# A change to a kernel

A Trainium2 kernel in Tile for eight cores. Each change is traced through the code before it is run; then its result is given, and at the end why.

## The inputs

From the reference program:

~~~python
kernel_name = 'mk_conv_seq_d2_conv_nchw256_cc1be4'
~~~

The reference program's inputs, by name, type and shape, before any split over the cores:

~~~text
x: bfloat16 [32, 256, 32, 32]
L0_conv_Wg: bfloat16 [128, 256]
L0_conv_bg: bfloat16 [128]
L0_conv_Wth: bfloat16 [128, 256]
L0_conv_bth: bfloat16 [128]
L0_conv_Wph: bfloat16 [128, 256]
L0_conv_bph: bfloat16 [128]
L0_conv_Ww: bfloat16 [256, 128]
L0_conv_bw: bfloat16 [256]
L0_conv_gamma: bfloat16 [256]
L0_conv_beta: bfloat16 [256]
L1_conv_weights: bfloat16 [256, 256, 3, 3]
L1_conv_gamma: bfloat16 [256]
L1_conv_beta: bfloat16 [256]
~~~

## The kernel

This version passes the check below. Parts that the changes do not touch are left out, as marked.

~~~python
import math
import ml_dtypes
import numpy as np
from concourse import bass, mybir
from concourse.libnrt import (
    PhysicalAddress,
    get_dma_mask_from_physical,
    logical_to_physical_core_id,
)
BF16 = mybir.dt.bfloat16
F16 = mybir.dt.float16
F32 = mybir.dt.float32
AF = mybir.ActivationFunctionType
ALU = mybir.AluOpType
ET = mybir.EngineType
AX = mybir.AxisListType
GROUPS = [list(range(8))]
J = 4
HW = 1024
PW = 34
EPS = 1e-5
G = 4
DIRECT = 2
NPIX = 32 * HW
O_X = 0
O_U = 16384
O_YP = 28672
O_ZZ = 36864
O_REC = 53248
O_P = 36864
O_TH = 69632
O_PH = 73728
O_G = 77824
O_YN = 84064
O_SGN = 90112
O_HS = 99328
O_UP = 108544
O_RAW = 117760
O_A = 127232
O_WY = 136576
O_V = 153664
O_YC = 153664
O_ZERO = 157760
def input_shard_spec():
    return {"x": (("core_a", "core_b", "hbm"), None, None, None)}
def kernel(tc, ins, outs):
# ... lines 47 to 51 left out
    with (
        tc.sbuf_pool(name="misc", bufs=1) as misc,
        tc.sbuf_pool(name="main", bufs=1) as main,
    ):
        xall = main.tile([128, J, 2, HW], BF16, name="x", offset=O_X)
        xt = [xall[:, j] for j in range(J)]
        wsm = misc.tile([128, 3, 256], BF16, name="wsm")
        ww = misc.tile([128, 2, 128], BF16, name="ww")
        identb = misc.tile([128, 128], BF16, name="identb")
        identh = misc.tile([128, 128], F16, name="identh")
        vecb = misc.tile([128, 16], BF16, name="vecb")
        vec = misc.tile([128, 16], F32, name="vec")
        raw = [main.tile([128, 2304], BF16, name=f"raw{h}", offset=O_RAW + h * 4608) for h in range(2)]
        def xview(j):
            return x_in[j].rearrange("(k p) h w -> p k (h w)", p=128)
        nc.scalar.dma_start(out=identb[:], in_=identb_d[:, :])
        for i, n in enumerate(("L0_conv_Wth", "L0_conv_Wph")):
            nc.scalar.dma_start(out=wsm[:, i, :], in_=ins[n][:, :])
        for k in range(2):
            nc.sync.dma_start(out=xt[0][:, k, :], in_=xview(0)[:, k, :])
        nc.sync.dma_start(out=wsm[:, 2, :], in_=ins["L0_conv_Wg"][:, :])
        with nc.allow_non_contiguous_dma("small vectors"):
            nc.gpsimd.dma_start(out=vecb[:, 0:1], in_=ins["L0_conv_bth"].rearrange("(p o) -> p o", o=1))
        nc.scalar.dma_start(out=ww[:], in_=ins["L0_conv_Ww"].rearrange("(k p) c -> p k c", p=128))
        nc.sync.dma_start(out=xt[1], in_=xview(1))
        wv = ins["L1_conv_weights"].rearrange("(k p) i a b -> k p (i a b)", p=128)
        for h in range(2):
            nc.sync.dma_start(out=raw[h][:], in_=wv[h])
        nc.sync.dma_start(out=xt[2], in_=xview(2))
        nc.sync.dma_start(out=xt[3], in_=xview(3))
        with nc.allow_non_contiguous_dma("small vectors"):
            for c, n in ((4, "L0_conv_gamma"), (6, "L0_conv_beta")):
                nc.sync.dma_start(out=vecb[:, c : c + 2], in_=ins[n].rearrange("(k p) -> p k", p=128))
            for c, n in ((8, "L1_conv_gamma"), (12, "L1_conv_beta")):
                for half in range(2):
                    nc.sync.dma_start(
                        out=vecb[half * 64 : half * 64 + 64, c : c + 4], in_=ins[n].rearrange("(g p) -> p g", p=64)
                    )
        nc.vector.tensor_copy(identh[:], identb[:])
        mhalf = misc.tile([128, 2], F32, name="mhalf")
        nc.gpsimd.memset(mhalf[:], -0.5)
        st1 = misc.tile([128, 2, 9, 6], F32, name="st1")
        mv1 = misc.tile([128, 2, 2], F32, name="mv1")
        rcv1 = misc.tile([128, 8, 4], F32, name="rcv1")
        gl1 = misc.tile([128, 2, 2], F32, name="gl1")
        s1 = misc.tile([128, 2], F32, name="s1")
        t1 = misc.tile([128, 2], F32, name="t1")
        tmp1 = misc.tile([128, 2], F32, name="tmp1")
        nm1 = misc.tile([128, 2], F32, name="nm1")
        asum = misc.tile([128, 2], F32, name="asum")
        asp = misc.tile([128, 2, 2], F32, name="asp")
        asg = misc.tile([128, 4], F32, name="asg")
        en = misc.tile([128, 4], F32, name="en")
        acc = misc.tile([128, G, 15], F32, name="acc")
        nc.gpsimd.memset(acc[:], 0.0)
        rsall = misc.tile([128, J, 8, 1], F32, name="rsall")
        inr = misc.tile([128, 2], F32, name="inr")
        inrb = misc.tile([128, 2], BF16, name="inrb")
        ones = misc.tile([128, 1], BF16, name="ones")
        flag = misc.tile([1, 1], mybir.dt.int32, name="flag")
        nc.gpsimd.memset(ones[:], 1.0)
        W1 = misc.tile([128, 2, 3, 64], BF16, name="W1")
        wT = misc.tile([128, 6, 128], BF16, name="wT")
        wwT = misc.tile([128, 2, 128], BF16, name="wwT")
        wyall = main.tile([128, J, 2, HW], F16, name="wy", offset=O_WY)
        wy = [wyall[:, j] for j in range(J)]
        U = main.tile([128, 2, 12, 256], BF16, name="U", offset=O_U)
        sgn = [main.tile([128, 9, 256], BF16, name=f"sgn{h}", offset=O_SGN + h * 4608) for h in range(2)]
        up = [main.tile([128, 2, 3, 256], BF16, name=f"up{h}", offset=O_UP + h * 3072) for h in range(2)]
        e02 = main.tile([128, 2, 3, 256], BF16, name="e02", offset=O_UP + 6144)
        def sign_weights(h, part):
            isl = slice(part * 128, part * 128 + 128)
            nc.scalar.activation(
                sgn[h][:, :, isl].rearrange("p t i -> p i t"),
                raw[h][:].rearrange("p (i t) -> p i t", t=9)[:, isl], AF.Sign,
            )
        def abs_weights(h, part):
            nc.vector.tensor_reduce(
                asp[:, h, part : part + 1], raw[h][:, part * 1152 : part * 1152 + 1152], AX.X, ALU.add,
                apply_absolute_value=True,
            )
            if part == 1:
                nc.vector.tensor_tensor(asum[:, h : h + 1], asp[:, h, 0:1], asp[:, h, 1:2], ALU.add)
        def prep_weights(h):
            nc.gpsimd.tensor_tensor(e02[:, h], sgn[h][:, 0:3], sgn[h][:, 6:9], ALU.add)
            nc.gpsimd.tensor_tensor(up[h][:, 0], e02[:, h], sgn[h][:, 3:6], ALU.add)
            nc.gpsimd.tensor_tensor(up[h][:, 1], e02[:, h], sgn[h][:, 3:6], ALU.subtract)
        def utrans(ps_tile, h, k, grp, eng):
            pt = ps_tile()
            for e in range(6):
                kk, kx = grp * 2 + e // 3, e % 3
                isl = slice(k * 128, (k + 1) * 128)
                if kk == 0:
                    src = sgn[h][:, kx, isl]
                elif kk == 3:
                    src = sgn[h][:, 6 + kx, isl]
                else:
                    src = up[h][:, kk - 1, kx, isl]
                nc.tensor.transpose(pt[:, e * 128 : (e + 1) * 128], src, identb[:])
            if eng is not None:
                evacuate_u(pt, h, k, grp, eng)
        def evacuate_u(pt, h, k, grp, eng):
            for half in range(2):
                e = grp * 6 + half * 3
                dst = U[:, k, e : e + 3, h * 128 : (h + 1) * 128]
                srcp = pt[:, half * 384 : half * 384 + 384].rearrange("p (e o) -> p e o", o=128)
                sc = 0.5 if half != grp else 1.0
                if eng == "v":
                    nc.vector.tensor_scalar_mul(dst, srcp, sc)
                else:
                    nc.scalar.activation(dst, srcp, AF.Copy, scale=sc)
        def w1trans(ps_tile):
            pt = ps_tile(BF16, 1024)
            for k in range(2):
                for kx in range(3):
                    e = k * 3 + kx
                    nc.tensor.transpose(
                        pt[:, e * 64 : e * 64 + 64], sgn[0][0:64, 3 + kx, k * 128 : (k + 1) * 128], identb[0:64, 0:64]
                    )
            nc.vector.tensor_copy(W1[:].rearrange("p a b c -> p (a b c)"), pt[:, :384])
        with tc.psum_pool(name="psA", bufs=1) as psA:
            def mm(dtype=F32, n=512):
                return psA.tile([128, n], dtype, name="mm", tag="mm", bufs=4)
            zero = main.tile([128, 512], BF16, name="zero", offset=O_ZERO)
            nc.vector.memset(zero[:], 0.0)
            def warm(n):
                ps = mm()
                for _ in range(n):
                    nc.tensor.matmul(ps[:], zero[:, :128], zero[:], start=True, stop=True)
            th, ph, gT, P, yn = {}, {}, {}, {}, {}
            def wtrans():
                pw = mm(BF16, 1024)
                for i in range(3):
                    for k in range(2):
                        q = i * 2 + k
                        nc.tensor.transpose(
                            pw[:, q * 128 : (q + 1) * 128], wsm[:, i, k * 128 : (k + 1) * 128], identb[:]
                        )
                nc.vector.tensor_copy(wT[:].rearrange("p a b -> p (a b)"), pw[:, :768])
            def wwtrans():
                pw = mm(BF16, 1024)
                for k in range(2):
                    nc.tensor.transpose(pw[:, k * 128 : (k + 1) * 128], ww[:, k, :], identb[:])
                nc.vector.tensor_copy(wwT[:].rearrange("p a b -> p (a b)"), pw[:, :256])
            pending = []
            def later(evacuate, wait=True):
                if wait:
                    pending.append(evacuate)
                else:
                    evacuate()
            def project(j, wi, n):
                d = ph if wi else th
                if n == 0:
                    o = (O_PH if wi else O_TH) + j % 2 * 2048
                    d[j] = main.tile([128, HW], F16, name=f"{'ph' if wi else 'th'}{j}", offset=o)
                ps = mm()
                for k in range(2):
                    nc.tensor.matmul(
                        ps[:], wT[:, wi * 2 + k, :], xt[j][:, k, n * 512 : (n + 1) * 512],
                        start=(k == 0), stop=(k == 1),
                    )
                dsl = d[j][:, n * 512 : (n + 1) * 512]
                if wi == 0 and j != 1 and j + n != 1:
                    later(lambda: nc.scalar.activation(dsl, ps[:], AF.Identity, bias=vec[:, 0:1]), j > 1)
                elif wi == 0:
                    nc.vector.tensor_scalar_add(dsl, ps[:], vec[:, 0:1])
                else:
                    nc.vector.tensor_copy(dsl, ps[:])
            def project_g(j, q):
                if q == 0:
                    gT[j] = main.tile([128, 8, 129], F16, name=f"g{j}", offset=O_G + j % 3 * 2080)
                    nc.gpsimd.memset(gT[j][:, :, 128:129], 1.0)
                ps = mm()
                for t in range(4):
                    m = q * 4 + t
                    for k in range(2):
                        nc.tensor.matmul(
                            ps[:, t * 128 : (t + 1) * 128], xt[j][:, k, m * 128 : (m + 1) * 128], wT[:, 4 + k, :],
                            start=(k == 0), stop=(k == 1),
                        )
# ... lines 232 to 234 left out
            def qkv(j):
                return [
                    lambda: project(j, 1, 0), lambda: project(j, 0, 0), lambda: project(j, 0, 1),
                    lambda: project(j, 1, 1), lambda: project_g(j, 0), lambda: project_g(j, 1),
                ]
            def ftile(j, m):
                if m == 0:
                    P[j] = main.tile([128, 8, HW], F16, name=f"P{j}", offset=O_P + (j % 2) * 16384)
                ps = psA.tile([128, HW], F32, name="f", tag="f", bufs=2)
                for n in range(2):
                    nc.tensor.matmul(
                        ps[:, n * 512 : (n + 1) * 512], ph[j][:, m * 128 : (m + 1) * 128],
                        th[j][:, n * 512 : (n + 1) * 512], start=True, stop=True,
                    )
                nc.scalar.activation(P[j][:, m, :], ps[:], AF.Exp)
            ypsum = {}
            def ytile(j, t):
                if t == 0:
                    yn[j] = main.tile([128, 8, 128], F16, name=f"yn{j}", offset=O_YN + (j % 2) * 2048)
# ... lines 254 to 274 left out
            def ytrans(j, n, tiles=range(4), eng="v"):
                a, b = tiles[0] * 128, tiles[-1] * 128 + 128
                pt = mm(F16, 1024)
                for t in tiles:
                    nc.tensor.transpose(pt[:, t * 128 : (t + 1) * 128], yn[j][:, n * 4 + t, :], identh[:])
                if tiles[0] == 0:
                    yc[j, n] = main.tile([128, 512], F16, name=f"yc{j}{n}", offset=O_YC + (j * 2 + n) % 4 * 1024)
                if eng == "v":
                    nc.vector.tensor_copy(yc[j, n][:, a:b], pt[:, a:b])
                else:
                    nc.scalar.copy(yc[j, n][:, a:b], pt[:, a:b])
            def wyout(j, n):
                for h in range(2):
                    ps = mm()
                    nc.tensor.matmul(ps[:], wwT[:, h, :], yc[j, n][:], start=True, stop=True)
                    nc.vector.bn_stats(st1[:, h, j * 2 + n, :], ps[:])
                    later(lambda h=h, ps=ps: nc.scalar.copy(wy[j][:, h, n * 512 : (n + 1) * 512], ps[:]))
            def fbank(dtype=F32, n=HW):
                return psA.tile([128, n], dtype, name="f", tag="f", bufs=2)
# ... lines 294 to 300 left out
                def stats(h):
                    nc.vector.bn_stats(st1[:, h, slot, :], part[h])
                    if w == 512:
                        nc.scalar.copy(wy[j][:, h, n * 512 : n * 512 + 512], part[h])
                    elif h == 1:
                        nc.scalar.copy(
                            wy[j][:, :, n * 512 + a : n * 512 + b], ps[0].rearrange("p (h c) -> p h c", h=2))
                return lambda: stats(0), lambda: stats(1)
            def in_range():
                r = rsall[:].rearrange("p a b c -> p (a b c)")
                junk = misc.tile([128, J * 8], BF16, name="junk")
                nc.vector.tensor_scalar(
                    junk[:], r, 1.0 / 60000.0, 0.0, ALU.is_ge, ALU.add, accum_out=inr[:, 0:1])
                nc.vector.tensor_scalar(
                    junk[:], r, 1.0 / 64.0, 0.0, ALU.is_le, ALU.add, accum_out=inr[:, 1:2])
            def count_flag(ps):
                for c in range(2):
                    nc.tensor.matmul(ps[0:1, 0:1], inrb[:, c : c + 1], ones[:], start=(c == 0), stop=(c == 1))
            def set_flag(ps):
                nc.vector.tensor_scalar(flag[:], ps[0:1, 0:1], float(2 * 128 * J * 8), None, ALU.not_equal)
            def shift1(k):
                nc.vector.scalar_tensor_tensor(
                    t1[:, k : k + 1], nm1[:, k : k + 1], s1[:, k : k + 1], vec[:, 6 + k : 7 + k], ALU.mult, ALU.add
                )
            def local_stats():
                for h in range(2):
                    nc.vector.bn_aggr(mv1[:, h, :], st1[:, h, :, :].rearrange("p a b -> p (a b)"))
                nc.vector.tensor_tensor(tmp1[:], mv1[:, :, 0], mv1[:, :, 0], ALU.mult)
                nc.vector.tensor_tensor(mv1[:, :, 1], tmp1[:], mv1[:, :, 1], ALU.add)
            def unsafe():
                return nc.values_load(flag[:], min_val=0, max_val=1) != 0
            def safe_attention(scratch, scores):
                o = 158784
                thf = main.tile([128, HW], F32, name="thf", offset=o)
                phf = main.tile([128, HW], F32, name="phf", offset=o + 4096)
                Ps = main.tile([128, HW], F16, name="Ps", offset=o + 8192)
                PT = main.tile([128, 8, 128], F16, name="PT", offset=o + 10240)
                gs = main.tile([128, 8, 128], F16, name="gs", offset=o + 12288)
                ys = main.tile([128, HW], F16, name="ys", offset=o + 14336)
                ycs = main.tile([128, 512], F16, name="ycs", offset=o + 16384)
                xs = main.tile([128, 2, HW], BF16, name="xs", offset=o + 17408)
                tht = main.tile([128, 128], F32, name="tht", offset=o + 21504)
                mx = misc.tile([128, 3], F32, name="mx")
# ... lines 344 to 349 left out
                with tc.For_i(0, J) as j:
# ... lines 351 to 389 left out
                    for n in range(2):
                        for t in range(4):
                            q = n * 4 + t
                            nc.tensor.transpose(
                                p0h[:, t * 128 : (t + 1) * 128], ys[:, q * 128 : (q + 1) * 128], identh[:]
                            )
                        nc.vector.tensor_copy(ycs[:], p0h[:, :512])
                        for h in range(2):
                            nc.tensor.matmul(p1, wwT[:, h, :], ycs[:], start=True, stop=True)
                            nc.vector.bn_stats(stf[:, h, bass.ds(j * 12 + n * 6, 6)], p1)
                            if n == 1:
# ... lines 401 to 403 left out
            with tc.manual_schedule(engines={ET.PE, ET.Activation, ET.DVE}):
# ... lines 405 to 412 left out
                for m in range(8):
                    ftile(0, m)
                    for piece in fill[: 2 if m < 2 else 1]:
                        piece()
                    fill = fill[2 if m < 2 else 1 :]
                abs_weights(0, 0)
                assert not fill
                for j in range(J - 1):
                    fill = {t: [] for t in range(8)}
# ... lines 422 to 461 left out
                ytile(j, 5)
                ytrans(j, 0, eng="s")
                ytile(j, 6)
                ytile(j, 7)
                ytrans(j, 1, (0, 1), eng="s")
                late = wyout_late(j, 0, 0, 512)
                in_range()
                u0 = mm(BF16, 1024)
                utrans(lambda: u0, 1, 0, 0, None)
                ytrans(j, 1, (2, 3), eng="s")
                evacuate_u(u0, 1, 0, 0, "s")
                for piece in late:
# ... lines 474 to 491 left out
                idle = mm()
                nc.tensor.matmul(idle[:], zero[:, :128], zero[:], start=True, stop=True)
                with tc.If(unsafe(), preferred_fallthrough_block=False):
                    safe_attention(scratch, scores)
# ... lines 496 to 498 left out
                for _ in range(11):
                    nc.tensor.matmul(idle[:], zero[:, :128], zero[:], start=True, stop=True)
            nc.vector.tensor_copy(vec[:, 4:16], vecb[:, 4:16])
            nc.vector.tensor_scalar_mul(vec[:, 4:6], vec[:, 4:6], math.sqrt(8.0))
            nc.vector.tensor_scalar_mul(vec[:, 8:12], vec[:, 8:12], math.sqrt(NPIX))
            with tc.collective(replica_groups=GROUPS, shared_outs=[rcv1[:]], sems=48) as cc:
                inc = cc.remote_dma_broadcast_einops(
                    rcv1[:], mv1[:].rearrange("p a b -> p (a b)"), remote_sem=cc.sems[0], repeat="R p f -> S p R f"
                )
                cc.wait_inc(cc.sems[0], inc, acquire=[rcv1[:]])
            with nc.allow_non_contiguous_dma("small vectors"):
                for half in range(2):
                    for q in range(2):
                        nc.sync.dma_start(
                            out=asg[half * 64 : half * 64 + 64, q::2], in_=asum[q * 64 : q * 64 + 64, :]
                        )
            nc.gpsimd.tensor_scalar_mul(asg[:], asg[:], 1.0 / (2304.0 * math.sqrt(EPS * NPIX)))
            nc.gpsimd.tensor_tensor(asg[:], asg[:], asg[:], ALU.mult)
            with tc.manual_schedule(engines={ET.DVE}):
                nc.vector.tensor_reduce(
                    gl1[:].rearrange("p a b -> p (a b)"), rcv1[:].rearrange("p r f -> p f r"), AX.X, ALU.add
                )
                nc.vector.scalar_tensor_tensor(
                    tmp1[:], gl1[:, :, 0], -0.125, gl1[:, :, 0], ALU.mult, ALU.mult
                )
                nc.vector.tensor_tensor(tmp1[:], tmp1[:], gl1[:, :, 1], ALU.add)
                nc.vector.tensor_scalar(tmp1[:], tmp1[:], 0.0, 8.0 * EPS, ALU.max, ALU.add)
                nc.gpsimd.tensor_tensor(tmp1[:], tmp1[:], mhalf[:], ALU.pow)
                nc.vector.tensor_scalar_mul(nm1[:], gl1[:, :, 0], -0.125)
                nc.vector.tensor_copy(wwT[0:1, 0, 0:1], identb[0:1, 0:1])
                nc.vector.tensor_tensor(s1[:], tmp1[:], vec[:, 4:6], ALU.mult)
                shift1(0)
        V = {}
        at = {}
        for j in range(J):
            for k in range(2):
                o = (O_A if j < 2 else O_RAW) + (j % 2 * 2 + k) * 2336
                at[j, k] = main.tile([128, PW * PW], BF16, name=f"a{j}{k}", offset=o)
                nc.gpsimd.memset(at[j, k][:], 0.0)
        rec = main.tile([128, 12, 7, 512], BF16, name="rec", offset=O_REC)
        zz = main.tile([128, G, J, 512], BF16, name="zz", offset=O_ZZ)
        with tc.psum_pool(name="psB", bufs=1) as psB:
            def bank():
                return psB.tile([128, 512], F32, name="M", tag="M", bufs=8)
            def aview(j, k):
                return at[j, k][:].rearrange("p (h w) -> p h w", w=PW)
            vt = {}
            def normalise(j, k):
                slot = (j * 2 + k) % 3
                if slot == 2:
                    vt[j, k] = misc.tile([128, HW], F16, name="vt", tag="vt", bufs=1)
                else:
                    o = O_YP + 4096 + slot * 2048
                    vt[j, k] = main.tile([128, HW], F16, name=f"vt{j}{k}", offset=o)
                if (j, k) == (0, 0):
                    nc.vector.tensor_scalar(
                        vt[j, k][:, :512], wy[j][:, k, :512], s1[:, 0:1], t1[:, 0:1], ALU.mult, ALU.add)
                    nc.scalar.activation(
                        vt[j, k][:, 512:], wy[j][:, k, 512:], AF.Identity, bias=t1[:, 0:1], scale=s1[:, 0:1])
                else:
                    nc.vector.tensor_scalar(
                        vt[j, k][:], wy[j][:, k, :], s1[:, k : k + 1], t1[:, k : k + 1], ALU.mult, ALU.add)
            def residual(j, k):
                av = aview(j, k)
                pieces = 2 if (j, k) == (0, 0) else 1
                rows = 32 // pieces
                for p in range(pieces):
                    csl = slice(p * rows * 32, (p + 1) * rows * 32)
                    z = xt[j][:, k, csl]
                    nc.vector.tensor_tensor(z, vt[j, k][:, csl], z, ALU.add)
                    nc.scalar.activation(
                        av[:, 1 + p * rows : 1 + (p + 1) * rows, 1:33], z.rearrange("p (h w) -> p h w", w=32), AF.Sign)
                for half in range(2):
                    for q in range(2):
                        nc.sync.dma_start(
                            out=zz[half * 64 : half * 64 + 64, k * 2 + q, j, :],
                            in_=xt[j][q * 64 : q * 64 + 64, k, half * 512 : half * 512 + 512],
                        )
            def wino_in(j, k, parts=range(4)):
                if k == 0 and 1 in parts:
                    V[j] = main.tile([128, 2, 4, 16, PW], BF16, name=f"V{j}", offset=O_V + j * 8704)
                a = aview(j, k)
                d = [a[:, i : i + 31 : 2, :] for i in range(4)]
                ops = (
                    (1, nc.vector, d[1], d[2], ALU.add), (2, nc.vector, d[2], d[1], ALU.subtract),
                    (0, nc.vector, d[0], d[2], ALU.subtract), (3, nc.gpsimd, d[1], d[3], ALU.subtract),
                )
                for c, eng, p, q, op in ops:
                    if c in parts:
                        eng.tensor_tensor(V[j][:, k, c], p, q, op)
            def ypt(g, j):
                return main.tile([128, 512], F16, name=f"yp{g}{j}", offset=O_YP + (g % 2) * 4096 + j * 1024)
            yp = {}
            def conv_direct(g, j):
                assert g == 0
                ps = bank()
                i = 0
                for k in range(2):
                    a = aview(j, k)
                    for ky in range(3):
                        for kx in range(3):
                            w = W1[:, k, kx, :] if ky == 1 else U[:, k, (9 if ky else 0) + kx, 0:64]
                            for half in range(2):
                                nc.tensor.matmul(
                                    ps[half * 64 : half * 64 + 64, :], w,
                                    a[:, half * 16 + ky : half * 16 + ky + 16, kx : kx + 32],
                                    start=(i == 0), stop=(i == 17), tile_position=(0, 64 * half),
                                )
                            i += 1
                y = yp[g, j] = ypt(g, j)
                nc.scalar.activation(y[:], ps[:], AF.Copy, accum_out=acc[:, g, 2 * j : 2 * j + 1])
                sq = misc.tile([128, 512], F16, name="sq", tag="sq", bufs=1)
                nc.scalar.activation(sq[:], ps[:], AF.Square, accum_out=acc[:, g, 8 + j : 9 + j])
            M, c1 = {}, {}
            def conv_pe(g, j):
                for pair in ((1, 2), (0, 3)):
                    ps = bank()
                    for o, kk in enumerate(pair):
                        M[g, j, kk] = ps[:, o * 256 : o * 256 + 256]
                        i = 0
                        for k in range(2):
                            for kx in range(3):
                                for half in range(2):
                                    nc.tensor.matmul(
                                        ps[half * 64 : half * 64 + 64, o * 256 : o * 256 + 256],
                                        U[:, k, kk * 3 + kx, g * 64 : g * 64 + 64],
                                        V[j][:, k, kk, half * 8 : half * 8 + 8, kx : kx + 32],
                                        start=(i == 0), stop=(i == 5), tile_position=(0, 64 * half),
                                    )
                                i += 1
                    if pair == (1, 2):
                        c1[g, j] = misc.tile([128, 512], F16, name="c1", tag="c1", bufs=3)
                        nc.scalar.copy(c1[g, j][:], ps[:])
            def conv_out(g, j):
                c = c1[g, j]
                ca = misc.tile([128, 512], F16, name="ca", tag="ca", bufs=1)
                y = yp[g, j] = ypt(g, j)
                yv = y[:].rearrange("p (t r w) -> p t r w", r=2, w=32)
                def r8(ap):
                    return ap.rearrange("p (t w) -> p t w", w=32)
                nc.vector.tensor_tensor(ca[:, :256], c[:, :256], c[:, 256:], ALU.add)
                nc.vector.tensor_tensor(ca[:, 256:], c[:, :256], c[:, 256:], ALU.subtract)
                nc.vector.scalar_tensor_tensor(
                    yv[:, :, 0, :], r8(ca[:, :256]), 0.0, r8(M[g, j, 0]), ALU.add, ALU.add,
                    accum_out=acc[:, g, 2 * j : 2 * j + 1],
                )
                nc.vector.scalar_tensor_tensor(
                    yv[:, :, 1, :], r8(ca[:, 256:]), 0.0, r8(M[g, j, 3]), ALU.add, ALU.subtract,
                    accum_out=acc[:, g, 2 * j + 1 : 2 * j + 2],
                )
                if j == J - 1:
                    sqv = misc.tile([128, 8, 32], F16, name="sqv", tag="sqv", bufs=1)
                    nc.vector.scalar_tensor_tensor(
                        sqv[:], yv[:, :, 1, :], 1.0, yv[:, :, 1, :], ALU.mult, ALU.mult, accum_out=acc[:, g, 14:15])
                    sq = misc.tile([128, 256], F16, name="sq", tag="sqh", bufs=1)
                    nc.scalar.activation(
                        sq[:].rearrange("p (t w) -> p t w", w=32), yv[:, :, 0, :], AF.Square,
                        accum_out=acc[:, g, 8 + j : 9 + j])
                else:
                    sq = misc.tile([128, 512], F16, name="sq", tag="sq", bufs=1)
                    nc.scalar.activation(sq[:], y[:], AF.Square, accum_out=acc[:, g, 8 + j : 9 + j])
            phase = tc.manual_schedule(engines={ET.PE, ET.Activation, ET.DVE, ET.Pool})
            phase.__enter__()
            halves = [(j, k) for j in range(J) for k in range(2)]
            normalise(0, 0)
            shift1(1)
            residual(0, 0)
            normalise(0, 1)
            for i in range(1, 6):
                normalise(*halves[i + 1])
                residual(*halves[i])
            conv_direct(0, 0)
            nc.vector.reciprocal(en[:], asg[:])
            normalise(3, 1)
            residual(3, 0)
            residual(3, 1)
            for d in range(2):
                nc.gpsimd.tensor_scalar_mul(acc[:, :, 12 + d], en[:], 1.0 / 32)
            conv_direct(0, 1)
            for j in (2, 3, 0):
                wino_in(j, 0)
                wino_in(j, 1)
            conv_pe(0, 2)
            conv_pe(0, 3)
            conv_out(0, 2)
            wino_in(1, 0, (1, 2, 3))
            conv_out(0, 3)
            wino_in(1, 0, (0,))
            wino_in(1, 1)
            for g in range(G):
                rcv2 = misc.tile([128, 2, 8, 15], F32, name=f"rcv2{g}")
                gl2 = misc.tile([128, 2], F32, name=f"gl2{g}")
                tm2 = misc.tile([128, 2], F32, name=f"tm2{g}")
                s2 = misc.tile([128, 1], F32, name=f"s2{g}")
                t2 = misc.tile([128, 1], F32, name=f"t2{g}")
                slots = [(g * 4 + j) % 12 for j in range(J)]
                with tc.collective(
                    replica_groups=GROUPS, shared_outs=[rcv2[:]], sems=1, stream="stats"
                ) as cc:
                    inc = 0
                    for dst in range(2):
                        for src in range(2):
                            inc += cc.remote_dma_broadcast_einops(
                                rcv2[dst * 64 : dst * 64 + 64, src], acc[src * 64 : src * 64 + 64, g, :],
                                remote_sem=cc.sems[0], repeat="R p f -> S p R f",
                            )
                    cc.wait_inc(cc.sems[0], inc, acquire=[rcv2[:]])
                with tc.collective(
                    replica_groups=GROUPS, shared_outs=[rec[:, s] for s in slots], sems=2 * J + 2, stream=f"ship{g % 2}",
                    alternate_barrier_sems=True,
                ) as cc:
                    if g + 1 < G:
                        conv_pe(g + 1, 0)
                    nc.vector.tensor_reduce(
                        gl2[:, 0:1], rcv2[:, :, :, 0:8].rearrange("p a r f -> p (a r) f"), AX.XY, ALU.add
                    )
                    nc.vector.tensor_reduce(
                        gl2[:, 1:2], rcv2[:, :, :, 8:15].rearrange("p a r f -> p (a r) f"), AX.XY, ALU.add
                    )
                    nc.vector.scalar_tensor_tensor(
                        tm2[:, 1:2], gl2[:, 0:1], -1.0 / NPIX, gl2[:, 0:1], ALU.mult, ALU.mult
                    )
                    nc.vector.tensor_scalar(
                        tm2[:, 1:2], tm2[:, 1:2], gl2[:, 1:2], en[:, g : g + 1], ALU.add, ALU.max)
                    nc.gpsimd.tensor_tensor(tm2[:, 1:2], tm2[:, 1:2], mhalf[:, 0:1], ALU.pow)
                    nc.vector.tensor_scalar_mul(tm2[:, 0:1], gl2[:, 0:1], -1.0 / NPIX)
                    nc.vector.tensor_tensor(s2[:], tm2[:, 1:2], vec[:, 8 + g : 9 + g], ALU.mult)
                    nc.vector.scalar_tensor_tensor(
                        t2[:], tm2[:, 0:1], s2[:], vec[:, 12 + g : 13 + g], ALU.mult, ALU.add
                    )
                    for j in range(J):
                        vb = misc.tile([128, 512], BF16, name="vb", tag="vb", bufs=3)
                        if j % 2 == 0:
                            nc.vector.tensor_scalar(vb[:], yp[g, j][:], s2[:], t2[:], ALU.mult, ALU.add)
                        else:
                            nc.scalar.activation(vb[:], yp[g, j][:], AF.Identity, bias=t2[:], scale=s2[:])
                        o = zz[:, g, j, :]
                        nc.vector.tensor_tensor(o, vb[:], o, ALU.add)
                    ship(tc, cc, out, zz, rec, slots, g)
                if g + 1 < G:
                    for j in range(J):
                        if j + 1 < J:
                            conv_pe(g + 1, j + 1)
                        conv_out(g + 1, j)
            phase.__exit__(None, None, None)
def ship(tc, cc, out, zz, rec, slots, g):
    nc = tc.nc
    csl = slice(g * 64, (g + 1) * 64)
    for arm in tc.SwitchCoreId([ET.Pool, ET.SP], n=128):
        r = arm.logical % 8
        base = arm.logical - r
        phys = [logical_to_physical_core_id(base + q, arm.node_id_4) for q in range(8)]
        masks = [None] + [get_dma_mask_from_physical(phys[q], phys[0]) for q in range(1, 8)]
        bits = [0] + [m.bit_count() for m in masks[1:]]
        near = [q for q in range(1, 8) if bits[q] == 16]
        far = [q for q in range(1, 8) if bits[q] != 16]
        if r == 0:
            cc.wait_entry_barrier(synchronizes=[])
            ov = out.rearrange("(r j) c a b -> j c r (a b)", j=J)
            for j in range(J):
                eng = nc.sync if j < 2 else nc.gpsimd
                eng.dma_start(
                    out=ov[j, csl, 0].rearrange("c (h n) -> h c n", h=2),
                    in_=zz[:, g, j],
                )
            for j in range(J):
                for q, ranks in enumerate((near, far)):
                    assert ranks == list(range(ranks[0], ranks[-1] + 1))
                    rsl = slice(ranks[0] - 1, ranks[-1])
                    dst = rec[:, slots[j], rsl]
                    cc.wait_inc(cc.sems[2 * j + q], sum(bits[a] for a in ranks), acquire=[dst])
                    for half in range(2):
                        nc.sync.dma_start(
                            out=ov[j, csl, ranks[0] : ranks[-1] + 1, half * 512 : half * 512 + 512],
                            in_=rec[half * 64 : half * 64 + 64, slots[j], rsl],
                        )
        else:
            pa = PhysicalAddress.from_phys(phys[0], node_id=arm.node_id_4)
            for j in range(J):
                cc.remote_dma(
                    rec[:, slots[j], r - 1, :], zz[:, g, j, :],
                    remote_sem=cc.sems[2 * j + (r in far)], pid=pa.pnc, routing_id=pa.rid,
                    dma_engine_mask=masks[r], local_sem=cc.sems[2 * J + (r in far)],
                )
            cc.wait_inc(
                cc.sems[2 * J + (r in far)], J * bits[r], acquire_for_writing=[zz[:, g]],
                block_collective=(g == G - 1),
            )
~~~

## The check

Each version is built for the chip and then run in the instruction-level simulator with its race detector on. The run must end, and the outputs must be finite and agree with the reference within bounds. A version can fail by a data race, a semaphore race, a deadlock, NaN or inf, wrong values, a read of memory that it has not written, or a refusal by the build. The simulator fills memory that was never written with NaN and refuses most reads of bytes that still belong to an earlier tile. Tile gives a tile its slot at its first write; tiles of one tag take their slots in the order in which the code first writes them, while other ready work may be reordered; a deadlock over slots is found when the kernel is built.

## Change 1, to the kernel above

~~~diff
--- before.py
+++ after.py
@@ -20,7 +20,6 @@
 PW = 34
 EPS = 1e-5
 G = 4
-DIRECT = 2
 NPIX = 32 * HW
 O_X = 0
 O_U = 16384
@@ -110,6 +109,7 @@
         ones = misc.tile([128, 1], BF16, name="ones")
         flag = misc.tile([1, 1], mybir.dt.int32, name="flag")
         nc.gpsimd.memset(ones[:], 1.0)
+        diag = misc.tile([128, 2, 128], F16, name="diag")
         W1 = misc.tile([128, 2, 3, 64], BF16, name="W1")
         wT = misc.tile([128, 6, 128], BF16, name="wT")
         wwT = misc.tile([128, 2, 128], BF16, name="wwT")
@@ -527,7 +527,6 @@
                 nc.vector.tensor_scalar_mul(nm1[:], gl1[:, :, 0], -0.125)
                 nc.vector.tensor_copy(wwT[0:1, 0, 0:1], identb[0:1, 0:1])
                 nc.vector.tensor_tensor(s1[:], tmp1[:], vec[:, 4:6], ALU.mult)
-                shift1(0)
         V = {}
         at = {}
         for j in range(J):
@@ -535,7 +534,7 @@
                 o = (O_A if j < 2 else O_RAW) + (j % 2 * 2 + k) * 2336
                 at[j, k] = main.tile([128, PW * PW], BF16, name=f"a{j}{k}", offset=o)
                 nc.gpsimd.memset(at[j, k][:], 0.0)
-        rec = main.tile([128, 12, 7, 512], BF16, name="rec", offset=O_REC)
+        rec = [main.tile([128, 7, 512], BF16, name=f"rec{i}", offset=O_REC + i * 7168) for i in range(12)]
         zz = main.tile([128, G, J, 512], BF16, name="zz", offset=O_ZZ)
         with tc.psum_pool(name="psB", bufs=1) as psB:
             def bank():
@@ -550,42 +549,43 @@
                 else:
                     o = O_YP + 4096 + slot * 2048
                     vt[j, k] = main.tile([128, HW], F16, name=f"vt{j}{k}", offset=o)
-                if (j, k) == (0, 0):
-                    nc.vector.tensor_scalar(
-                        vt[j, k][:, :512], wy[j][:, k, :512], s1[:, 0:1], t1[:, 0:1], ALU.mult, ALU.add)
+                nc.vector.tensor_scalar(
+                    vt[j, k][:], wy[j][:, k, :], s1[:, k : k + 1], t1[:, k : k + 1], ALU.mult, ALU.add)
+            def residual(j, k):
+                z = xt[j][:, k, :]
+                nc.vector.tensor_tensor(z, vt[j, k][:], z, ALU.add)
+                if j > 0:
                     nc.scalar.activation(
-                        vt[j, k][:, 512:], wy[j][:, k, 512:], AF.Identity, bias=t1[:, 0:1], scale=s1[:, 0:1])
-                else:
-                    nc.vector.tensor_scalar(
-                        vt[j, k][:], wy[j][:, k, :], s1[:, k : k + 1], t1[:, k : k + 1], ALU.mult, ALU.add)
-            def residual(j, k):
-                av = aview(j, k)
-                pieces = 2 if (j, k) == (0, 0) else 1
-                rows = 32 // pieces
-                for p in range(pieces):
-                    csl = slice(p * rows * 32, (p + 1) * rows * 32)
-                    z = xt[j][:, k, csl]
-                    nc.vector.tensor_tensor(z, vt[j, k][:, csl], z, ALU.add)
-                    nc.scalar.activation(
-                        av[:, 1 + p * rows : 1 + (p + 1) * rows, 1:33], z.rearrange("p (h w) -> p h w", w=32), AF.Sign)
+                        aview(j, k)[:, 1:33, 1:33], z.rearrange("p (h w) -> p h w", w=32), AF.Sign)
                 for half in range(2):
                     for q in range(2):
                         nc.sync.dma_start(
                             out=zz[half * 64 : half * 64 + 64, k * 2 + q, j, :],
                             in_=xt[j][q * 64 : q * 64 + 64, k, half * 512 : half * 512 + 512],
                         )
-            def wino_in(j, k, parts=range(4)):
-                if k == 0 and 1 in parts:
+            def sign_first():
+                zp = {}
+                for k in range(2):
+                    for n in range(2):
+                        zp[k, n] = bank()
+                        nc.tensor.matmul(
+                            zp[k, n][:], identb[:], xt[0][:, k, n * 512 : (n + 1) * 512], start=True, stop=False)
+                for k in range(2):
+                    nc.vector.tensor_scalar_mul(diag[:, k, :], identh[:], s1[:, k : k + 1])
+                    shift1(k)
+                    for n in range(2):
+                        nc.tensor.matmul(
+                            zp[k, n][:], diag[:, k, :], wy[0][:, k, n * 512 : (n + 1) * 512], start=False, stop=True)
+                        nc.scalar.activation(
+                            aview(0, k)[:, 1 + n * 16 : 17 + n * 16, 1:33],
+                            zp[k, n][:].rearrange("p (h w) -> p h w", w=32), AF.Sign, bias=t1[:, k : k + 1])
+            def wino_in(j, k, c, eng):
+                if j not in V:
                     V[j] = main.tile([128, 2, 4, 16, PW], BF16, name=f"V{j}", offset=O_V + j * 8704)
                 a = aview(j, k)
                 d = [a[:, i : i + 31 : 2, :] for i in range(4)]
-                ops = (
-                    (1, nc.vector, d[1], d[2], ALU.add), (2, nc.vector, d[2], d[1], ALU.subtract),
-                    (0, nc.vector, d[0], d[2], ALU.subtract), (3, nc.gpsimd, d[1], d[3], ALU.subtract),
-                )
-                for c, eng, p, q, op in ops:
-                    if c in parts:
-                        eng.tensor_tensor(V[j][:, k, c], p, q, op)
+                p, q, op = ((0, 2, ALU.subtract), (1, 2, ALU.add), (2, 1, ALU.subtract), (1, 3, ALU.subtract))[c]
+                eng.tensor_tensor(V[j][:, k, c], d[p], d[q], op)
             def ypt(g, j):
                 return main.tile([128, 512], F16, name=f"yp{g}{j}", offset=O_YP + (g % 2) * 4096 + j * 1024)
             yp = {}
@@ -646,7 +646,7 @@
                     yv[:, :, 1, :], r8(ca[:, 256:]), 0.0, r8(M[g, j, 3]), ALU.add, ALU.subtract,
                     accum_out=acc[:, g, 2 * j + 1 : 2 * j + 2],
                 )
-                if j == J - 1:
+                if j == (0 if g else J - 1):
                     sqv = misc.tile([128, 8, 32], F16, name="sqv", tag="sqv", bufs=1)
                     nc.vector.scalar_tensor_tensor(
                         sqv[:], yv[:, :, 1, :], 1.0, yv[:, :, 1, :], ALU.mult, ALU.mult, accum_out=acc[:, g, 14:15])
@@ -659,32 +659,42 @@
                     nc.scalar.activation(sq[:], y[:], AF.Square, accum_out=acc[:, g, 8 + j : 9 + j])
             phase = tc.manual_schedule(engines={ET.PE, ET.Activation, ET.DVE, ET.Pool})
             phase.__enter__()
-            halves = [(j, k) for j in range(J) for k in range(2)]
-            normalise(0, 0)
-            shift1(1)
-            residual(0, 0)
-            normalise(0, 1)
-            for i in range(1, 6):
+            def wino_all(j):
+                for k in range(2):
+                    wino_in(j, k, 3, nc.gpsimd)
+                for c in (1, 2, 0):
+                    for k in range(2):
+                        wino_in(j, k, c, nc.vector)
+            sign_first()
+            halves = [(j, k) for j in range(1, J) for k in range(2)]
+            normalise(*halves[0])
+            for i in range(4):
                 normalise(*halves[i + 1])
                 residual(*halves[i])
-            conv_direct(0, 0)
             nc.vector.reciprocal(en[:], asg[:])
-            normalise(3, 1)
-            residual(3, 0)
-            residual(3, 1)
             for d in range(2):
                 nc.gpsimd.tensor_scalar_mul(acc[:, :, 12 + d], en[:], 1.0 / 32)
-            conv_direct(0, 1)
-            for j in (2, 3, 0):
-                wino_in(j, 0)
-                wino_in(j, 1)
+            residual(3, 0)
+            conv_direct(0, 0)
+            wino_all(1)
+            normalise(3, 1)
+            residual(3, 1)
+            conv_pe(0, 1)
+            wino_all(2)
             conv_pe(0, 2)
+            wino_all(3)
+            for c in (3, 0):
+                for k in range(2):
+                    wino_in(0, k, c, nc.gpsimd)
+            conv_out(0, 1)
             conv_pe(0, 3)
             conv_out(0, 2)
-            wino_in(1, 0, (1, 2, 3))
+            normalise(0, 0)
+            normalise(0, 1)
             conv_out(0, 3)
-            wino_in(1, 0, (0,))
-            wino_in(1, 1)
+            residual(0, 0)
+            residual(0, 1)
+            order = [1, 2, 3, 0]
             for g in range(G):
                 rcv2 = misc.tile([128, 2, 8, 15], F32, name=f"rcv2{g}")
                 gl2 = misc.tile([128, 2], F32, name=f"gl2{g}")
@@ -704,11 +714,11 @@
                             )
                     cc.wait_inc(cc.sems[0], inc, acquire=[rcv2[:]])
                 with tc.collective(
-                    replica_groups=GROUPS, shared_outs=[rec[:, s] for s in slots], sems=2 * J + 2, stream=f"ship{g % 2}",
+                    replica_groups=GROUPS, shared_outs=[rec[s][:] for s in slots], sems=2 * J + 2, stream=f"ship{g % 2}",
                     alternate_barrier_sems=True,
                 ) as cc:
                     if g + 1 < G:
-                        conv_pe(g + 1, 0)
+                        conv_pe(g + 1, order[0])
                     nc.vector.tensor_reduce(
                         gl2[:, 0:1], rcv2[:, :, :, 0:8].rearrange("p a r f -> p (a r) f"), AX.XY, ALU.add
                     )
@@ -735,11 +745,15 @@
                         o = zz[:, g, j, :]
                         nc.vector.tensor_tensor(o, vb[:], o, ALU.add)
                     ship(tc, cc, out, zz, rec, slots, g)
+                if g == 0:
+                    for c in (1, 2):
+                        for k in range(2):
+                            wino_in(0, k, c, nc.vector)
                 if g + 1 < G:
-                    for j in range(J):
-                        if j + 1 < J:
-                            conv_pe(g + 1, j + 1)
-                        conv_out(g + 1, j)
+                    for i in range(J):
+                        if i + 1 < J:
+                            conv_pe(g + 1, order[i + 1])
+                        conv_out(g + 1, order[i])
             phase.__exit__(None, None, None)
 def ship(tc, cc, out, zz, rec, slots, g):
     nc = tc.nc
@@ -765,18 +779,18 @@
                 for q, ranks in enumerate((near, far)):
                     assert ranks == list(range(ranks[0], ranks[-1] + 1))
                     rsl = slice(ranks[0] - 1, ranks[-1])
-                    dst = rec[:, slots[j], rsl]
+                    dst = rec[slots[j]][:, rsl]
                     cc.wait_inc(cc.sems[2 * j + q], sum(bits[a] for a in ranks), acquire=[dst])
                     for half in range(2):
                         nc.sync.dma_start(
                             out=ov[j, csl, ranks[0] : ranks[-1] + 1, half * 512 : half * 512 + 512],
-                            in_=rec[half * 64 : half * 64 + 64, slots[j], rsl],
+                            in_=rec[slots[j]][half * 64 : half * 64 + 64, rsl],
                         )
         else:
             pa = PhysicalAddress.from_phys(phys[0], node_id=arm.node_id_4)
             for j in range(J):
                 cc.remote_dma(
-                    rec[:, slots[j], r - 1, :], zz[:, g, j, :],
+                    rec[slots[j]][:, r - 1, :], zz[:, g, j, :],
                     remote_sem=cc.sems[2 * j + (r in far)], pid=pa.pnc, routing_id=pa.rid,
                     dma_engine_mask=masks[r], local_sem=cc.sems[2 * J + (r in far)],
                 )
~~~

### Trace

**1. The diff, in order.**
- `DIRECT` removed; no printed line reads it.
- `diag` added: misc, `[128, 2, 128]` F16, 512 bytes per partition.
- `shift1(0)` removed from the statistics block.
- `rec` split into twelve tiles of 7168 bytes, at `O_REC + i * 7168`.
- `normalise` loses its image-0 split. `residual` loses its pieces, and its Sign for j = 0.
- `sign_first` added: four tag-M banks, `diag`, `t1`, `at[0, k]`.
- `wino_in` writes one part c on a named engine.
- Column 14 of `acc` is filled at j = 0 when g > 0.
- Order: image 1 goes through `conv_pe`, image 0 alone stays direct in g = 0, and `order = [1, 2, 3, 0]`.
- `wino_in(0, k, 1 and 2)` follows the ship of g = 0.
- `ship` indexes `rec[slots[j]]`.

**2. `t1` and `s1`.** Who writes `t1[:, 0:1]` before its first read? `sign_first` issues `shift1(k)` before the Sign that takes `bias=t1[:, k : k + 1]`, for both k. `normalise(1, 0)` comes later still. `s1` and `nm1` come from the statistics block, which keeps both lines. Each byte has its writer.

**3. `sign_first` arithmetic.** The first matmul has stationary `identb` and moving `xt[0][:, k, 512 columns]`, both BF16, with `start=True`. It leaves x in the bank. The second has `diag` and `wy[0]`, both F16, with `start=False`, and adds s1·wy. Does another group's start clear these bits? `bank()` is `[128, 512]` F32, exactly 2 KiB, and each `zp[k, n]` has its own. The Trainium skill's PSUM page confines a first matmul's clearing to its own bank. Sign then sees x + s1·wy + t1, the same z. 512 columns become 16 rows of 32, put at rows 1..16 and 17..32, inside the border.

**4. Precision.** `diag` rounds s1 to F16, a relative 2^-11; the old path rounded the whole `vt` to F16. The flips near zero are of similar rarity. Range: with `EPS` 1e-5, 1/sqrt(var + EPS) is at most 316 times gamma, far below F16's maximum for an ordinary gamma. Image 0's residual value still goes through `normalise(0, k)`. This change does not distort values noticeably.

**5. `xt[0]`.** `residual(0, k)` overwrites it in place after the identity matmuls read it. These are tracked tile accesses, written in that order, so Tile orders the write behind the PE read. `wy[0]` likewise is read by the diag matmuls and `normalise(0, k)` before anything reuses its bytes.

**6. `vt` slots.** (j·2+k)%3 gives (1,0)→2, (1,1)→0, (2,0)→1, (2,1)→2, (3,0)→0, (3,1)→1, (0,0)→0, (0,1)→1. `normalise(2, 1)` needs the single buffer of (1,0), read by `residual(1, 0)` two trips earlier. `normalise(3, 0)` follows `residual(1, 1)`, and `normalise(3, 1)` follows `residual(2, 0)`. `normalise(0, 0)` and `(0, 1)` follow `residual(3, 0)` and `(3, 1)`. `yp` of g = 1 covers 32768..36864, these same bytes; its first write, `conv_out(1, 1)`, follows `residual(0, 1)`. No reuse waits on later work of the same queue.

**7. Banks and c1.** In PE order: zp take 1 to 4, direct 5, (0,1) 6 and 7, (0,2) 8 and 9, (0,3) 10 and 11, (1,1) 12 and 13, (1,2) 14 and 15. Banks 9 to 12 reuse zp, freed by the four Signs at the head of ACT. Bank 13 reuses direct's, freed by ACT's Square. Bank 14 needs c1(0,1)'s copy; 15 needs c1(0,2)'s copy or `conv_out(0, 1)`, both long issued. c1 has three buffers; the fourth, (1,1), needs `conv_out(0, 1)`. All releases precede.

**8. Cross-engine cycle?** DVE starts with diag, on which PE waits; PE feeds ACT's Signs. Next, ACT's Signs of images 1 and 2 need only DVE's residuals. `conv_direct(0, 0)` sits on ACT before the Sign of (3,1), but needs only `at[0]`, W1 and U. DVE's `wino_all(3)` waits for that Sign, and nothing ahead of it on ACT needs DVE work after `wino_all(3)`. `conv_out(0, 1)` needs c1(0,1), which needs `V[1]`, finished earlier on DVE and Pool. The graph goes forward only.

**9. `V` coverage.** `wino_all` writes c = 3 on Pool and 1, 2, 0 on DVE, for both k. `V[0]` gets 3 and 0 on Pool before the loop, and 1 and 2 on DVE after the first ship. Its first reader is `conv_pe(1, 0)`, the fourth in `order`, after all of them. The operand table matches the old one: d0−d2, d1+d2, d2−d1, d1−d3. Pool's operands are SBUF, hence legal.

**10. `acc`.** In g = 0 the direct image 0 fills columns 0 and 8, and column 1 keeps its memset 0. Images 1, 2 and 3 fill 2..7 and 9..11; j = 3 puts its second half of squares in 14. In g > 0, j = 0 does that. Exactly one image per g fills column 14, and its column 8+j holds only the other half. The sums stay complete.

**11. `rec` overlaps.** Does a peer's write land on live data now that `at[0]` is read after ship 0? g = 0 takes tiles 0..3, bytes 53248..81920; g = 1 takes 81920..110592; g = 2 takes 110592..139264. `at[0, 0]` and `at[0, 1]` lie at 127232..131904, inside tile 10. The late `wino_in(0, k, 1 and 2)` are issued in the g = 0 trip, before the g = 2 collective that names tile 10 in `shared_outs`. Tile 11 reaches 139264, into `wy[0]`, whose last readers precede the loop. A single `rec` would have claimed `at[0]` at g = 0; the split removes that. g = 3 returns to 0..3 under the same names.

**12. `ship` shapes.** `rec[slots[j]][:, rsl]` is `[128, n, 512]`, the half reads are `[64, n, 512]`, and the remote target is `[128, 512]`. Semaphore indices and increments are untouched.

**13. Space.** Misc, from the printed lines and padded to 32 bytes: 6912 from `wsm` through `wwT`, 96 for `junk` and `mx`, 2048 `vt`, 1024 `sq`, 3072 c1, 1024 `ca`, 1024 for `sqv` and `sqh`, 3840 `rcv2`, 512 for its small tiles, 3072 `vb`, 512 `diag`: 23136. Main ends at 153664 + 34816 = 188480. Together 211616, against about 208 KiB usable by the skill's SBUF page; about 1,200 remain. Lines are left out, so the sum cannot be completed; the printed part fits.

**14. Weighing.** The riskiest new access is the late read of `at[0]` under `rec`'s range; it is closed by `slots = [(g * 4 + j) % 12 ...]` with separate tiles, which puts tile 10 at g = 2. The unfinished space sum is the remaining doubt. The forecast is that the version passes.

Verdict before the run: it passes the check (chance of passing: 82 in 100).

### Result

The version passed the check.

## Why change 1 passed

A near version deadlocked:

~~~text
concourse.bass_interp.DeadlockException: Deadlock detected!
Tile rec_1228 (needed by I-1590, InstRemoteDMABroadcastHostgenTriggerAnt from kernel.py::716) is waiting for a slot of tag 'offset=53248 bytes=86016 bufs=1 align_bytes=32' of pool 'main' (bufs=1); live tiles on the bytes of that tag's free slots: a00_1212, a01_1214.
If tiles on the same bytes must be live at the same time, give one of them other bytes, for example with offset= or a larger ring window.
Core 0, ins I-1591, InstRegisterAlu from kernel.py::716 deadlocked waiting for instruction I-1590, InstRemoteDMABroadcastHostgenTriggerAnt from kernel.py::716 to start in instruction I-1591
[cut]
~~~

From that version to this one:

~~~diff
--- before.py
+++ after.py
@@ -535,5 +535,5 @@
                 at[j, k] = main.tile([128, PW * PW], BF16, name=f"a{j}{k}", offset=o)
                 nc.gpsimd.memset(at[j, k][:], 0.0)
-        rec = main.tile([128, 12, 7, 512], BF16, name="rec", offset=O_REC)
+        rec = [main.tile([128, 7, 512], BF16, name=f"rec{i}", offset=O_REC + i * 7168) for i in range(12)]
         zz = main.tile([128, G, J, 512], BF16, name="zz", offset=O_ZZ)
         with tc.psum_pool(name="psB", bufs=1) as psB:
@@ -715,5 +715,5 @@
                     cc.wait_inc(cc.sems[0], inc, acquire=[rcv2[:]])
                 with tc.collective(
-                    replica_groups=GROUPS, shared_outs=[rec[:, s] for s in slots], sems=2 * J + 2, stream=f"ship{g % 2}",
+                    replica_groups=GROUPS, shared_outs=[rec[s][:] for s in slots], sems=2 * J + 2, stream=f"ship{g % 2}",
                     alternate_barrier_sems=True,
                 ) as cc:
@@ -780,10 +780,10 @@
                     assert ranks == list(range(ranks[0], ranks[-1] + 1))
                     rsl = slice(ranks[0] - 1, ranks[-1])
-                    dst = rec[:, slots[j], rsl]
+                    dst = rec[slots[j]][:, rsl]
                     cc.wait_inc(cc.sems[2 * j + q], sum(bits[a] for a in ranks), acquire=[dst])
                     for half in range(2):
                         nc.sync.dma_start(
                             out=ov[j, csl, ranks[0] : ranks[-1] + 1, half * 512 : half * 512 + 512],
-                            in_=rec[half * 64 : half * 64 + 64, slots[j], rsl],
+                            in_=rec[slots[j]][half * 64 : half * 64 + 64, rsl],
                         )
         else:
@@ -791,5 +791,5 @@
             for j in range(J):
                 cc.remote_dma(
-                    rec[:, slots[j], r - 1, :], zz[:, g, j, :],
+                    rec[slots[j]][:, r - 1, :], zz[:, g, j, :],
                     remote_sem=cc.sems[2 * j + (r in far)], pid=pa.pnc, routing_id=pa.rid,
                     dma_engine_mask=masks[r], local_sem=cc.sems[2 * J + (r in far)],
~~~

The place most likely to break is image 0. Its padded tiles now stay live past the first ship, because `wino_in(0, k, c, nc.vector)` for c = 1 and 2 is issued after it.

In the near version `rec` is one tile, 53248..139264 (86016 bytes). It covers `at[0, 0]` (127232..129544) and `at[0, 1]` (129568..131880). The message says `rec` waits for a slot while a00 and a01 are live, and that I-1590, from the ship's `with tc.collective(`, needs it.

Likely cycle, not named by the message: I-1590 holds Pool, so the later Pool `ALU.pow` on `tm2` cannot run. DVE's `s2` needs it, and the late `wino_in`, which would release a00 and a01, stands behind `s2` in DVE's order.

The split into `rec{i}` of 7168 bytes prevents this. At g = 0 `shared_outs` names only tiles 0..3, ending at 81920. Tile 10 (124928..132096) is first named at g = 2, after the late reads in code order.

The kernel before the change also had one `rec`, but there every `wino_in` of image 0 preceded the loop. The rule is the message's: a tile gets its slot only when live tiles on its bytes are released.

On a chip. No chip run of this version is shown, and a pass in the simulator leaves that open.

The trace in hindsight. The forecast was right. Step 11 decided it: it placed `at[0, 0]` and `at[0, 1]` inside tile 10, put that tile at g = 2, and said "A single `rec` would have claimed `at[0]` at g = 0". It did not draw the cycle through Pool and DVE. The recount agrees: 23136 misc bytes, 188480 main end, about 1,200 left, and the bank order of step 7.

Step 13 left its sum open over left-out lines; the pass settles that the space suffices in this build. Step 4's "similar rarity" of sign flips was a guess; the pass shows only that the outputs stay within bounds on these inputs.

To carry over. When a change moves a tile's last read past the first write of another tile on the same bytes, compare the whole byte range of the later tile as declared, not only the slices written then, and check whether the releasing read stands behind that write in the engines' order.
